# A change to a kernel

A Trainium2 kernel in raw Bass. Each change is traced through the code before it is run; then its result is given, and at the end why.

## The inputs

From the reference program:

~~~python
kernel_name = 'mk_flamingo_gated_d2_seqx_r8_74ca0c'
~~~

The reference program's inputs, by name, type and shape:

~~~text
x: float32 [128, 64, 128]
ctx_1024: float32 [128, 64, 128]
g_xattn: float32 [2]
g_ffn: float32 [2]
L0_xattn_Wq: float32 [128, 128]
L0_xattn_bq: float32 [128]
L0_xattn_Wk: float32 [128, 128]
L0_xattn_bk: float32 [128]
L0_xattn_Wv: float32 [128, 128]
L0_xattn_bv: float32 [128]
L0_xattn_Wo: float32 [128, 128]
L0_xattn_bo: float32 [128]
L0_ffn_W1: float32 [8, 128, 512]
L0_ffn_b1: float32 [8, 512]
L0_ffn_W2: float32 [8, 512, 128]
L0_ffn_b2: float32 [8, 128]
L1_xattn_W_vk: float32 [128, 128]
L1_xattn_b_vk: float32 [128]
L1_xattn_W_lk: float32 [128, 128]
L1_xattn_b_lk: float32 [128]
L1_xattn_W_vv: float32 [128, 128]
L1_xattn_b_vv: float32 [128]
L1_xattn_W_lv: float32 [128, 128]
L1_xattn_b_lv: float32 [128]
L1_ffn_gate_w: float32 [8, 128]
L1_ffn_gate_bias: float32 [8]
L1_ffn_w1: float32 [8, 128, 128]
L1_ffn_w3: float32 [8, 128, 128]
L1_ffn_w2: float32 [8, 128, 128]
L1_ffn_sw1: float32 [256, 128]
L1_ffn_sw3: float32 [256, 128]
L1_ffn_sw2: float32 [128, 256]
~~~

## The kernel

This version passes the check below. Parts that the changes do not touch are left out, as marked.

~~~python
from contextlib import ExitStack
import concourse.bass as bass
from concourse import mybir
F32 = mybir.dt.float32
F32R = mybir.dt.float32r
I32 = mybir.dt.int32
ALU = mybir.AluOpType
ACT = mybir.ActivationFunctionType
X = mybir.AxisListType.X
P = 128
D = 128
TILES = 4
CH = TILES * P
SEQ = 64
HEADS, HD = 16, 8
HH = HEADS * HEADS
E0, FJ = 8, 4
E1, SHARED = 8, 2
UNITS = SHARED + E1
# ... lines 20 to 27 left out
BLOCKS = (4, 4, 4, 4)
NC = sum(BLOCKS)
RT = 2 * P
KMAX = 2 * max(BLOCKS)
GT = KMAX + 1
NT = [2 * s + 7 for s in BLOCKS]
ROWS = (8 * GT + 7) * RT
W2C = FJ * D + FJ
FIRST = [sum(BLOCKS[:b]) for b in range(len(BLOCKS))]
LAST = [sum(BLOCKS[:b + 1]) - 1 for b in range(len(BLOCKS))]
TILE0 = [sum(NT[:b]) for b in range(len(BLOCKS))]
BLOCK_OF = [b for b, s in enumerate(BLOCKS) for _ in range(s)]
TBLOCK = [b for b, n in enumerate(NT) for _ in range(n)]
NTILES = sum(NT)
STEP, PRE, C0 = {}, {}, []
_end = -1
for _b in range(len(BLOCKS)):
    _first = max(8 * LAST[_b] + 27, _end + 1)
    PRE[_first - 1] = TILE0[_b]
    for _n in range(2 * NT[_b]):
        STEP[_first + _n] = 2 * TILE0[_b] + _n
    _end = _first + 2 * NT[_b] - 1
# ... lines 50 to 55 stand in the diff
C_LATER = {0: "xt2", 1: "sc", 2: "lv", 4: "val", 5: "att", 7: "xt3"}
def a_part(tick):
    return tick // 8 - 1, tick % 8
def c_parts(tick):
    return [(c, tick - C0[c]) for c in range(NC) if -4 <= tick - C0[c] < 8]
def d_parts(tick):
    return [(c, tick - C0[c] - 8) for c in range(NC) if 0 <= tick - C0[c] - 8 <= 8]
def has(c):
    return 0 <= c < NC
def same_block(n):
    return n + 1 < 2 * NTILES and TBLOCK[n // 2] == TBLOCK[(n + 1) // 2]
class Signal:
    def __init__(self, sem, per):
        self.sem, self.per = sem, per
    def at(self, c, k=None):
        return c * self.per + (self.per if k is None else k)
def tail_uses(tick):
    s, k = a_part(tick)
    p, r = s + 1, s - 1
# ... lines 75 to 84 stand in the diff
            order += [(None, stages[k], c) for c, k in c_parts(tick) if k in stages]
        for i, name, c in order:
            if i is None:
                i, turn = turn, 1 - turn
            count[i] += 1
# ... lines 90 to 95 stand in the diff
                  ("slot", 4 * NC), ("nt", 8), ("end", 8), ("gap", 8), ("skipped", 8), ("h", max(NT)), ("u", max(NT))):
    SM[_name] = slice(_at, _at + _n)
    _at += _n
assert _at <= CH
def build(nc, x, ctx_in, g_x, g_f, w_small, w1, w2, w13, w2u, bias_rows, bias_cols, bias2, out):
    x_v = x.rearrange("(c j p) d -> c p j d", j=TILES, p=P)
    out_v = out.rearrange("(c j p) d -> c p j d", j=TILES, p=P)
    xs = [nc.dram_tensor(f"xs{b}", (ROWS, 2 * D), F32, kind="Internal").ap() for b in range(len(BLOCKS))]
    x2d = [nc.dram_tensor(f"x2d{b}", (NT[b] * RT, D), F32, kind="Internal").ap() for b in range(len(BLOCKS))]
    w1s = nc.dram_tensor("w1s", (E0 + 1, P, 2 * FJ * P), F32, kind="Internal").ap()
    with ExitStack() as stack:
# ... lines 107 to 116 left out
        w13_hi, w13_lo = sb("w13_hi", [P, UNITS * 2 * P], F32R), sb("w13_lo", [P, UNITS * 2 * P], F32R)
        w2u_sb = sb("w2u_sb", [P, UNITS, D])
        brow, bcol = sb("brow", [P, BROWS]), sb("bcol", [P, 2])
        gates_raw, tg, tgh = sb("gates_raw", [P, 4]), sb("tg", [P, 4]), sb("tgh", [P, 1])
        ident, upper, ones = sb("ident", [P, P]), sb("upper", [P, P]), sb("ones", [P, P])
# ... lines 122 to 124 left out
        full_i, full = sb("full_i", [P, E0, KMAX], I32), sb("full", [P, E0, KMAX])
        tile_i, tile_f = sb("tile_i", [1, max(NT)], I32), sb("tile_f", [1, max(NT)])
        upto, below = sb("upto", [1, E0, E0]), sb("below", [P, E0, E0])
        before = sb("before", [P, E1, E1])
# ... lines 129 to 155 left out
        xb = [sb(f"xb{i}", [P, 2, 2 * D]) for i in range(3)]
# ... lines 157 to 159 left out
        bt_hi = [sb(f"bt_hi{i}", [P, RT], F32R) for i in range(2)]
        bt_lo = [sb(f"bt_lo{i}", [P, RT], F32R) for i in range(2)]
# ... lines 162 to 171 left out
        x3 = sb("x3", [P, TILES, D])
        xn3 = sb("xn3", [P, TILES, D])
        ut_hi, ut_lo = sb("ut_hi", [P, CH], F32R), sb("ut_lo", [P, CH], F32R)
        su, hu = sb("su", [P, 2, CH]), sb("hu", [P, 2, CH])
        xd = sb("xd", [P, TILES, D])
        lg_sum, lg, sc1, scg, bs1, gate = (sb(n, [P, TILES, E1]) for n in ("lg_sum", "lg", "sc1", "scg", "bs1", "gate"))
        lmx, lsum, lrec = (sb(n, [P, TILES]) for n in ("lmx", "lsum", "lrec"))
        cmp_gt, cmp_eq = sb("cmp_gt", [P, TILES, E1, E1]), sb("cmp_eq", [P, TILES, E1, E1])
        rank = sb("rank", [P, TILES, E1])
        ve01, nmean01, rstd01, nmr01 = (sb(f"{n}01", [P, 2, TILES]) for n in ("ve", "nmean", "rstd", "nmr"))
        stats, mv23 = sb("stats", [P, 4, TILES, 6]), sb("mv23", [P, 2, TILES, 2])
        ve23, nmean23, rstd23, nmr23 = (sb(f"{n}23", [P, 2, TILES]) for n in ("ve", "nmean", "rstd", "nmr"))
        raw = [hu[:, i, :] for i in range(2)]
        M = [bank("MA"), bank("MC")]
# ... lines 186 to 191 stand in the diff
        mx0, rec0 = (sm(n).rearrange("p (t h) -> p t h", t=TILES) for n in ("mx", "rec"))
        hle = sm("hle").rearrange("p (t n) -> p t n", t=TILES)
        slot_f = sm("slot").rearrange("p (c t) -> p c t", t=TILES)
        def tiles(b):
            return b[:, :].rearrange("p (j d) -> p j d", j=TILES)
        s_ws, s_rows, s_cols, s_g, s_w2u = (sem(f"s_{n}") for n in ("ws", "rows", "cols", "g", "w2u"))
        s_pool, s_act0, s_dve0 = sem("s_pool_consts"), sem("s_act_consts"), sem("s_dve_consts")
        PIECES = E0 + 5
        ld_raw = [signal(f"ld_raw{i}", 16) for i in range(2)]
        raw_hi, raw_lo = signal("raw_hi", 2), signal("raw_lo")
# ... lines 202 to 215 left out
        tab_s, home_s = signal("table_ready", 13), signal("homes_ready", 4 + max(BLOCKS))
# ... lines 217 to 220 left out
        pe_bt, bt_hi_s, bt_lo_s = signal("pe_bt"), signal("bt_hi_ready"), signal("bt_lo_ready")
        pe_z, relu_s = signal("pe_z", FJ), signal("relu_ready", FJ)
        pe_y, x2_s = signal("pe_y"), signal("x2_ready")
# ... lines 224 to 230 left out
        silu_s, hu_s = signal("silu_ready", UNITS), signal("hu_ready", UNITS)
        pe_f, xd_s = signal("pe_ffn1", 1 + E1), signal("xd_step", 1 + E1)
        st_out = signal("st_out", 16)
        block = stack.enter_context(nc.Block())
        def filled(eng, name, c):
            i, n = USE[name, c]
            eng.wait_ge(m_full[i], n)
            return M[i]
        def emptied(eng, name, c):
            i, n = USE[name, c]
            eng.wait_ge(m_free[i], n)
        def free_of(name, c):
            return m_free[USE[name, c][0]]
        CONV0 = 9
        def conv_piece(i):
# ... lines 246 to 248 left out
            ns = slice((i - E0) * 512, (i - E0 + 1) * 512)
# ... lines 250 to 252 left out
        def _(sp):
            def load_tile(t):
                b, i = TBLOCK[t], t - TILE0[TBLOCK[t]]
                if i == 0:
                    for r in (LAST[b] - 1, LAST[b]):
                        for st in st_xs[r % 2]:
                            sp.wait_ge(st.sem, st.at(r // 2))
                    sp.wait_ge(st_zero.sem, st_zero.at(0))
                    sp.wait_ge(st_pad.sem, st_pad.at(b))
                if t >= 3:
                    sp.wait_ge(x2_s.sem, x2_s.at(t - 3))
                u = sp.value_load(tab_u[b][0:1, i:i + 1], min_val=0, max_val=8 * GT + 6)
                sp.dma_start(xb[t % 3][:, :, :], xs[b][bass.ds(u * RT, RT)].rearrange("(k p) d -> p k d", p=P)).then_inc(ld_xb[t % 3].sem, 16)
            def load_w1(t):
                b, i = TBLOCK[t], t - TILE0[TBLOCK[t]]
                if t >= 2:
                    sp.wait_ge(pe_z.sem, pe_z.at(2 * (t - 2) + 1))
                else:
                    for k in range(4):
                        sp.wait_ge(st_w1[k].sem, 48 if k == 0 else 32)
                h = sp.value_load(tab_h[b][0:1, i:i + 1], min_val=0, max_val=E0 - 1)
                sp.dma_start(w1b[t % 2][:, :, :].bitcast(F32), w1s[bass.ds(h, 2)].rearrange("e p n -> p e n")).then_inc(ld_w1[t % 2].sem, 16)
            def load_w2(t):
                b, i = TBLOCK[t], t - TILE0[TBLOCK[t]]
                if t >= 2:
                    sp.wait_ge(pe_y.sem, pe_y.at(2 * (t - 2) + 1))
                h = sp.value_load(tab_h[b][0:1, i:i + 1], min_val=0, max_val=E0 - 1)
                sp.dma_start(w2b[t % 2][:, :, :], w2[bass.ds(h, 2)].rearrange("e p n -> p e n")).then_inc(ld_w2[t % 2].sem, 16)
                sp.dma_start(b2b[t % 2][:], bias2[bass.ds(h, 2)]).then_inc(ld_w2[t % 2].sem, 16)
            def store_x2(t):
                b, i = TBLOCK[t], t - TILE0[TBLOCK[t]]
                sp.wait_ge(x2_s.sem, x2_s.at(t))
                sp.dma_start(x2d[b][i * RT:(i + 1) * RT].rearrange("(k p) d -> p k d", p=P), x2s[t % 2][:, :, :]).then_inc(st_x2[t % 2].sem, 16)
# ... lines 286 to 298 left out
            sp.dma_start(w2u_sb[:, :, :].rearrange("p a n -> p (a n)"), w2u).then_inc(s_w2u, 16)
# ... lines 300 to 303 left out
            for tick in range(TICKS):
# ... lines 305 to 318 left out
                if 0 <= i < PIECES:
                    if i >= 2:
                        sp.wait_ge(raw_lo.sem, raw_lo.at(i - 2))
                    sp.dma_start(raw[i % 2], conv_piece(i)[0]).then_inc(ld_raw[i % 2].sem, 16)
                if 0 <= i - 2 < E0:
                    e = i - 2
                    sp.wait_ge(raw_lo.sem, raw_lo.at(e))
                    part = w1b[(e // 2) % 2][:, e % 2, :].bitcast(F32)
                    sp.dma_start(w1s[e], part).then_inc(st_w1[e % 4].sem, 16)
                    if e == 0:
                        sp.dma_start(w1s[E0], part).then_inc(st_w1[e % 4].sem, 16)
                if k == 1 and r - 1 in LAST:
                    b = BLOCK_OF[r - 1]
                    pads(b)
                if tick + 1 in PRE:
                    t = PRE[tick + 1]
                    load_tile(t)
                    load_w1(t)
                    load_w2(t)
                    load_tile(t + 1)
# ... lines 339 to 355 stand in the diff
                            filled(sp, "lv", c - 1)
                        sp.dma_start(ctx2_t[:], ctx_in[:, c * CH:(c + 1) * CH]).then_inc(ld_cc.sem, 16)
                for d in range(NC):
                    if tick == C0[d] + 17:
                        sp.wait_ge(xd_s.sem, xd_s.at(d))
                        sp.dma_start(out_v[d], xd[:]).then_inc(st_out.sem, 16)
            sp.wait_ge(st_out.sem, st_out.at(NC - 1))
        @block.gpsimd
        def _(pool):
            def consts():
                pool.memset(ident[:], 0.0).then_inc(s_pool, 1)
# ... lines 367 to 370 left out
                pool.memset(below[:], float(RT)).then_inc(s_pool, 1)
# ... lines 372 to 378 left out
                pool.affine_select(out=before[:], in_=before[:], compare_op=ALU.is_ge, fill=0.0, base=-1,
                                   pattern=[[1, E1], [-1, E1]], channel_multiplier=0).then_inc(s_pool, 1)
# ... lines 381 to 417 left out
            def times_k(a, t):
# ... lines 419 to 425 left out
                kk = kv_sb[a % 2][:, t, 0:D].rearrange("p (e d) -> p e d", e=HEADS)
# ... lines 427 to 448 left out
            def gather(c, js):
                b = BLOCK_OF[c]
                last = TILE0[b] + NT[b] - 1
# ... lines 452 to 483 left out
        def _(act):
            def weights():
# ... lines 486 to 488 left out
                act.activation(wg_high[:, 0:E1], ws[:, WG:WSMALL], ACT.Copy).then_inc(s_act0, 1)
            def normed(k, dst, src, c):
# ... lines 491 to 497 left out
                for j in range(TILES):
                    last = act.activation(dst(j), src(j), ACT.Identity, bias=nmr[:, j:j + 1], scale=rstd[:, j:j + 1])
                last.then_inc(ln_done[k].sem, 1)
            def plain(dst, name, c):
                b = filled(act, name, c)
                act.activation(dst, b[:], ACT.Copy).then_inc(free_of(name, c), 1)
            def with_bias(dst, name, c, col):
                b = filled(act, name, c)
                act.activation(dst, b[:], ACT.Identity, bias=bcol[:, col:col + 1]).then_inc(free_of(name, c), 1)
            def relus(n, js):
                t, e = n // 2, n % 2
                act.wait_ge(ld_w2[t % 2].sem, ld_w2[t % 2].at(t // 2))
                if n >= 2:
                    act.wait_ge(pe_y.sem, pe_y.at(n - 2))
                act.wait_ge(pe_z.sem, pe_z.at(n, js[-1] + 1))
                for j in js:
# ... lines 514 to 523 stand in the diff
                act.activation(sv, sv, ACT.Exp, scale=HD ** -0.5).then_inc(exp0.sem, 1)
            def unit_silu(d, u):
# ... lines 526 to 532 stand in the diff
            act.wait_ge(s_cols, 16)
            for tick in range(TICKS):
                s, k = a_part(tick)
                p, a, r = s + 1, s, s - 1
                if tick in STEP:
                    n = STEP[tick]
# ... lines 539 to 544 stand in the diff
                    exp_heads(a, 0)
                if k == 4:
                    if has(p):
                        if has(p - 1):
                            filled(act, "xt0", p - 1)
# ... lines 550 to 559 left out
                if 0 <= i < PIECES:
# ... lines 561 to 564 left out
                    act.activation(hi, raw[i % 2], ACT.Copy).then_inc(raw_hi.sem, 1)
                    act.wait_ge(raw_hi.sem, raw_hi.at(i, 1))
                    if i >= 2:
                        act.wait_ge(raw_lo.sem, raw_lo.at(i - 2))
                    act.activation(ZD[i % 2][:], hi.bitcast(F32), ACT.Copy).then_inc(raw_hi.sem, 1)
                for c, kc in c_parts(tick):
# ... lines 571 to 574 left out
                    if kc == 2:
# ... lines 576 to 578 left out
                        emptied(act, "sc", c)
                        act.activation(sc_sb[:], sc_sb[:], ACT.Exp, scale=D ** -0.5).then_inc(exp1.sem, 1)
                    if kc == 4:
                        plain(blockdiag_t[:, :, :].rearrange("p j n -> p (j n)"), "bdt", c)
                for d, kd in d_parts(tick):
                    if kd == 2 and not has(d + 1):
                        act.wait_ge(lsub.sem, lsub.at(d))
# ... lines 586 to 595 stand in the diff
                            filled(act, "xt2", c - 1)
                        normed(2, lambda j: xn2[:, j, :], lambda j: x2[c % 2][:, j, :], c)
                    if kc == 0:
                        plain(xt2[:], "xt2", c)
                    if kc == 7:
                        if has(c - 1):
                            filled(act, "xt3", c - 1)
                        normed(3, lambda j: xn3[:, j, :], lambda j: x3[:, j, :], c)
                        b = filled(act, "xt3", c)
                        if has(c - 1):
                            act.wait_ge(pe_gate.sem, pe_gate.at(c - 1))
                        act.activation(ut_hi[:], b[:], ACT.Copy).then_inc(ut_hi_s.sem, 1)
                for d, kd in d_parts(tick):
                    if 2 * kd + 1 in UNIT_IN:
                        unit_silu(d, UNIT_IN[2 * kd + 1])
# ... lines 611 to 613 left out
        def _(dve):
# ... lines 615 to 629 left out
            def norm_stats(k, src, c):
                ve, nmean = (ve01[:, k, :], nmean01[:, k, :]) if k < 2 else (ve23[:, k - 2, :], nmean23[:, k - 2, :])
                mv = sm("mv", 8 * k, 8).rearrange("p (j n) -> p j n", j=TILES) if k < 2 else mv23[:, k - 2]
                for j in range(TILES):
                    last = dve.bn_stats(stats[:, k, j, :], src(j))
                last.then_inc(ln_stats[k].sem, 1)
                dve.wait_ge(ln_stats[k].sem, ln_stats[k].at(c, 1))
                for j in range(TILES):
                    last = dve.bn_aggr(mv[:, j, :], stats[:, k, j, :])
# ... lines 639 to 733 left out
            def table(r):
                b = BLOCK_OF[r]
                n = NT[b]
                s = tab_s.sem
                bank_ = filled(dve, "totals", r)
                t_nt, t_end, t_gap = sm("nt"), sm("end"), sm("gap")
                t_h, t_u = sm("h"), sm("u")
                dve.tensor_tensor(out=t_cmp[:], in0=bank_[:, 0:E0].unsqueeze(2).broadcast_to([P, E0, KMAX]), in1=full[:], op=ALU.is_gt).then_inc(s, 1)
                dve.tensor_copy(tab_pad[b][:], bank_[0:1, 0:E0]).then_inc(free_of("totals", r), 1)
                emptied(dve, "totals", r)
                dve.wait_ge(tab_s.sem, tab_s.at(b, 1))
                dve.tensor_reduce(out=t_nt, in_=t_cmp[:], axis=X, op=ALU.add).then_inc(s, 1)
                dve.wait_ge(tab_s.sem, tab_s.at(b, 2))
                dve.tensor_tensor(out=t_cum[:], in0=t_nt[0:1, :].unsqueeze(1).broadcast_to([1, E0, E0]), in1=upto[:], op=ALU.mult).then_inc(s, 1)
                dve.tensor_scalar(t_gap, t_nt, -1.0, float(GT), ALU.mult, ALU.add).then_inc(s, 1)
                dve.wait_ge(tab_s.sem, tab_s.at(b, 4))
                dve.tensor_reduce(out=t_end[0:1, :], in_=t_cum[:], axis=X, op=ALU.add).then_inc(s, 1)
                dve.wait_ge(tab_s.sem, tab_s.at(b, 5))
                dve.tensor_tensor(out=t_ge[:, 0:n, :], in0=t_end[0:1, :].unsqueeze(1).broadcast_to([1, n, E0]),
                                  in1=tile_f[:, 0:n].unsqueeze(2).broadcast_to([1, n, E0]), op=ALU.is_le).then_inc(s, 1)
                dve.wait_ge(tab_s.sem, tab_s.at(b, 6))
                dve.tensor_reduce(out=t_h[0:1, 0:n], in_=t_ge[:, 0:n, :], axis=X, op=ALU.add).then_inc(s, 1)
                dve.tensor_tensor(out=t_gg[:, 0:n, :], in0=t_ge[:, 0:n, :], in1=t_gap[0:1, :].unsqueeze(1).broadcast_to([1, n, E0]),
                                  op=ALU.mult).then_inc(s, 1)
                dve.wait_ge(tab_s.sem, tab_s.at(b, 8))
                dve.tensor_reduce(out=t_u[0:1, 0:n], in_=t_gg[:, 0:n, :], axis=X, op=ALU.add).then_inc(s, 1)
                dve.tensor_scalar(t_h[0:1, 0:n], t_h[0:1, 0:n], float(E0 - 1), None, ALU.min).then_inc(s, 1)
                dve.wait_ge(tab_s.sem, tab_s.at(b, 10))
                dve.tensor_tensor(out=t_u[0:1, 0:n], in0=t_u[0:1, 0:n], in1=tile_f[:, 0:n], op=ALU.add).then_inc(s, 1)
                dve.tensor_copy(tab_h[b][:], t_h[0:1, 0:n]).then_inc(s, 1)
                dve.wait_ge(tab_s.sem, tab_s.at(b, 12))
                dve.tensor_copy(tab_u[b][:], t_u[0:1, 0:n]).then_inc(s, 1)
                dve.wait_ge(tab_s.sem, tab_s.at(b))
            def find_homes(r):
                b = BLOCK_OF[r]
                c0, n, h = FIRST[b], BLOCKS[b], home_s.sem
                t_gap, t_skipped = sm("gap"), sm("skipped")
                dve.tensor_tensor(out=t_skip[:], in0=t_gap.unsqueeze(1).broadcast_to([P, E0, E0]), in1=below[:], op=ALU.mult).then_inc(h, 1)
                dve.wait_ge(home_s.sem, home_s.at(b, 1))
                dve.tensor_reduce(out=t_skipped, in_=t_skip[:], axis=X, op=ALU.add).then_inc(h, 1)
                dve.wait_ge(home_s.sem, home_s.at(b, 2))
                for i in range(n):
                    dve.tensor_tensor(out=t_over[:, i, :, :], in0=oh_all[:, c0 + i, 0:TILES, :],
                                      in1=t_skipped.unsqueeze(1).broadcast_to([P, TILES, E0]), op=ALU.mult).then_inc(h, max(BLOCKS) + 1 - n if i == 0 else 1)
                dve.wait_ge(home_s.sem, home_s.at(b, 2 + max(BLOCKS)))
                dve.tensor_reduce(out=t_home[:, 0:n, :], in_=t_over[:, 0:n, :, :], axis=X, op=ALU.add).then_inc(h, 1)
                dve.wait_ge(home_s.sem, home_s.at(b, 3 + max(BLOCKS)))
                dve.tensor_tensor(out=homes[:, c0:c0 + n, :], in0=slot_f[:, c0:c0 + n, :], in1=t_home[:, 0:n, :], op=ALU.subtract).then_inc(h, 1)
# ... lines 782 to 788 stand in the diff
                    dve.wait_ge(st_x2[t % 2].sem, st_x2[t % 2].at(t // 2 - 1))
                dve.scalar_tensor_tensor(out=x2s[t % 2][:, :, :], in0=YB[:, 0:RT].rearrange("p (k d) -> p k d", k=2), scalar=tgh[:, 0:1],
                                         in1=xb[t % 3][:, :, 0:D], op0=ALU.mult, op1=ALU.add).then_inc(x2_s.sem, 1)
            def biased(row, dst, *use):
                b = filled(dve, *use)
                dve.tensor_tensor(out=dst[:], in0=tiles(b), in1=brow[:, row:row + D].unsqueeze(1).broadcast_to([P, TILES, D]),
                                  op=ALU.add).then_inc(free_of(*use), 1)
            def score_max(c):
                b = filled(dve, "sc", c)
# ... lines 798 to 800 left out
                dve.tensor_tensor(out=sc_sb[:], in0=sv, in1=mx1[:].unsqueeze(2).broadcast_to([P, TILES, SEQ]),
                                  op=ALU.subtract).then_inc(free_of("sc", c), 1)
            def score_parts(c):
                dve.wait_ge(exp1.sem, exp1.at(c))
                dve.tensor_reduce(out=sum1[:], in_=sc_sb[:], axis=X, op=ALU.add).then_inc(bd_s.sem, 1)
# ... lines 806 to 808 left out
                for h in range(2):
                    ps = slice(h * SEQ, (h + 1) * SEQ)
                    dve.tensor_tensor(out=blockdiag[ps, :, h * SEQ:(h + 1) * SEQ], in0=sc_sb[ps, :, :],
                                      in1=rec1[ps, :].unsqueeze(2).broadcast_to([SEQ, TILES, SEQ]),
                                      op=ALU.mult).then_inc(bd_s.sem, 1)
            def residual3(c):
                b = filled(dve, "att", c)
                if has(c - 1):
                    dve.wait_ge(ln_done[3].sem, ln_done[3].at(c - 1))
                    dve.wait_ge(xd_s.sem, xd_s.at(c - 1, 1))
                dve.scalar_tensor_tensor(out=x3[:], in0=tiles(b), scalar=tg[:, 1:2], in1=x2[c % 2][:], op0=ALU.mult, op1=ALU.add).then_inc(free_of("att", c), 1)
# ... lines 820 to 830 left out
            def route_tokens(d):
                r = route.sem
                dve.wait_ge(lexp.sem, lexp.at(d))
                dve.tensor_reduce(out=lsum[:], in_=lg[:], axis=X, op=ALU.add).then_inc(r, 1)
# ... lines 835 to 837 left out
                dve.tensor_tensor(out=sc1[:], in0=lg[:], in1=lrec[:].unsqueeze(2).broadcast_to([P, TILES, E1]), op=ALU.mult).then_inc(r, 1)
                dve.wait_ge(route.sem, route.at(d, 3))
                dve.tensor_tensor(out=bs1[:], in0=sc1[:], in1=brow[:, BG:BG + E1].unsqueeze(1).broadcast_to([P, TILES, E1]),
                                  op=ALU.add).then_inc(r, 1)
                dve.tensor_scalar(scg[:], sc1[:], tg[:, 3:4], None, ALU.mult).then_inc(r, 1)
# ... lines 843 to 848 left out
                dve.tensor_tensor(out=cmp_eq[:], in0=cmp_eq[:], in1=before[:].unsqueeze(1).broadcast_to([P, TILES, E1, E1]),
                                  op=ALU.mult).then_inc(r, 1)
                dve.wait_ge(route.sem, route.at(d, 8))
                dve.tensor_tensor(out=cmp_gt[:], in0=cmp_gt[:], in1=cmp_eq[:], op=ALU.add).then_inc(r, 1)
                dve.wait_ge(route.sem, route.at(d, 9))
                dve.tensor_reduce(out=rank[:], in_=cmp_gt[:], axis=X, op=ALU.add).then_inc(r, 1)
                dve.wait_ge(route.sem, route.at(d, 10))
                dve.scalar_tensor_tensor(out=gate[:], in0=rank[:], scalar=2.0, in1=scg[:], op0=ALU.is_lt, op1=ALU.mult).then_inc(r, 1)
                dve.wait_ge(route.sem, route.at(d, 11))
            def unit_gated(d, u):
                dve.wait_ge(silu_s.sem, silu_s.at(d, u + 1))
                dve.wait_ge(pe_gate.sem, pe_gate.at(d, u + 1))
                if u >= 2:
# ... lines 862 to 868 stand in the diff
                if u == 1:
# ... lines 870 to 888 stand in the diff
                p, a, r = s + 1, s, s - 1
                if k == 0:
                    if has(r):
                        head_out(r, 3)
                        head_scale(r, 1)
                    if r - 1 in LAST:
                        table(r - 1)
                        find_homes(r - 1)
                if k == 1:
                    if has(a):
                        head_scores(a, 0)
                    if has(p):
                        dve.wait_ge(ld_x.sem, ld_x.at(p))
                        norm_stats(0, lambda j: x0[:, j, :], p)
# ... lines 903 to 908 left out
                if k == 3:
                    if has(a):
                        head_scores(a, 2)
                    if has(r):
                        row = xrow[r % 2]
                        emptied(dve, "wo", r)
# ... lines 915 to 935 left out
                        queries(p)
                if k == 7:
                    if has(a):
                        head_out(a, 2)
                    if has(r):
                        pick_slots(r)
                i = tick - CONV0 - 1
                if 0 <= i < PIECES:
# ... lines 944 to 949 stand in the diff
                for c, kc in c_parts(tick):
                    if kc == -2:
                        for j in range(TILES):
# ... lines 953 to 956 left out
                    if kc == 3:
                        score_parts(c)
                for d, kd in d_parts(tick):
# ... lines 960 to 971 stand in the diff
                    if kc == 2:
                        biased(BLV, lv_sb, "lv", c)
                    if kc == 4:
                        b = filled(dve, "val", c)
                        dve.tensor_tensor(out=u_sb[:], in0=tiles(b), in1=lv_sb[:], op=ALU.add).then_inc(free_of("val", c), 1)
                    if kc == 5:
                        residual3(c)
                    if kc == 7:
                        dve.wait_ge(ut_hi_s.sem, ut_hi_s.at(c))
                        b = filled(dve, "xt3", c)
                        dve.tensor_tensor(out=ut_lo[:], in0=b[:], in1=ut_hi[:].bitcast(F32), op=ALU.subtract).then_inc(free_of("xt3", c), 1)
# ... lines 983 to 985 left out
        def _(pe):
            made = [0, 0]
            def fill(name, c):
                i, n = USE[name, c]
                made[i] += 1
                assert made[i] == n
                if n > 1:
                    pe.wait_ge(m_free[i], n - 1)
                return M[i]
            def full(name, c):
                return m_full[USE[name, c][0]]
            def transposes(bank_, src):
                for j in range(TILES):
                    last = pe.transpose(bank_[:, j * P:(j + 1) * P], src[:, j, :], ident[:])
                return last
            def by_token(bank_, t, w, width, which=range(TILES), start=True):
                for n, j in enumerate(which):
                    last = pe.matmul(bank_[:, n * width:(n + 1) * width], t[:, j * P:(j + 1) * P], ws[:, w:w + width], start=start, stop=start or j == which[-1])
                return last
            def three(dst, l_hi, l_lo, r_hi, r_lo):
                pe.matmul(dst, l_hi, r_hi, start=True, stop=False)
# ... lines 1007 to 1021 stand in the diff
                w = w1b[t % 2]
                for j in js:
                    three(ZB[j // 2][:, (j % 2) * RT:(j % 2 + 1) * RT], w[:, e, j * P:(j + 1) * P], w[:, e, 512 + j * P:512 + (j + 1) * P],
                          bt_hi[t % 2][:], bt_lo[t % 2][:]).then_inc(pe_z.sem, 1)
            def expert_out(n):
                t, e = n // 2, n % 2
                if e == 0:
                    if t > 0:
                        pe.wait_ge(x2_s.sem, x2_s.at(t - 1))
                    pe.wait_ge(ld_w2[t % 2].sem, ld_w2[t % 2].at(t // 2))
                    pe.matmul(YB[:, 0:RT], ones[0:2, :], b2b[t % 2][:].unsqueeze(1).broadcast_to([2, 2, D]), start=True, stop=False)
                pe.wait_ge(relu_s.sem, relu_s.at(n))
                for kk in range(2):
                    for f in range(FJ):
                        last = pe.matmul(YB[:, kk * P:(kk + 1) * P], hid[n % 2][:, f, kk * P:(kk + 1) * P], w2b[t % 2][:, e, f * D:(f + 1) * D],
# ... lines 1037 to 1067 stand in the diff
                    unit_out(d, UNIT_OUT[pos])
                if pos in UNIT_IN:
                    unit_in(d, UNIT_IN[pos])
            def attention(tick):
                for _, name, c in tail_uses(tick):
                    b = fill(name, c)
                    if name == "ot":
                        pe.wait_ge(o_ready.sem, o_ready.at(c))
                        transposes(b, o_sb[c % 2]).then_inc(full(name, c), 1)
                    if name == "wo":
                        emptied(pe, "ot", c)
                        pe.matmul(b[:], ones[0:1, :], brow[0:1, BO:BO + D].unsqueeze(1).broadcast_to([1, TILES, D]), start=True, stop=False)
                        by_token(b, ot, WO, D, start=False).then_inc(full(name, c), 1)
                    if name in ("kv0", "kv1"):
                        half = int(name[2])
                        pe.wait_ge(ld_ca.sem, ld_ca.at(c))
                        by_token(b, ctx_t, WKV, 2 * D, (2 * half, 2 * half + 1)).then_inc(full(name, c), 1)
                    if name == "xt0":
                        pe.wait_ge(ln_done[0].sem, ln_done[0].at(c))
                        transposes(b, xn0).then_inc(full(name, c), 1)
                    if name == "q":
                        emptied(pe, "xt0", c)
                        by_token(b, xt0, WQ, D).then_inc(full(name, c), 1)
                    if name == "rank":
# ... lines 1092 to 1096 left out
                        for j in range(TILES - 1):
                            last = pe.matmul(b[:, (j + 1) * E0:cols], ones[:], o[:, j, :].unsqueeze(1).broadcast_to([P, TILES - 1 - j, E0]),
# ... lines 1099 to 1102 left out
            def cross(name, c):
                b = fill(name, c)
                done = full(name, c)
                if name == "lg":
                    emptied(pe, "xt3", c)
                    for j in range(TILES):
                        js = slice(j * P, (j + 1) * P)
                        cols = slice(2 * j * E1, 2 * (j + 1) * E1)
                        pe.matmul(b[:, cols], ut_hi[:, js], wg_parts[:], start=True, stop=False)
                        last = pe.matmul(b[:, cols], ut_lo[:, js], wg_high[:], start=False, stop=True)
# ... lines 1113 to 1122 left out
                if name == "sc":
                    emptied(pe, "vk", c)
                    emptied(pe, "lk", c)
                    for j in range(TILES):
                        for h in range(2):
                            ts = slice(j * P + h * SEQ, j * P + (h + 1) * SEQ)
                            last = pe.matmul(b[h * SEQ:(h + 1) * SEQ, j * SEQ:(j + 1) * SEQ], vk_t[:, ts], lk_t[:, ts], start=True, stop=True)
                    last.then_inc(done, 1)
                if name == "vv":
                    by_token(b, xt2, WVV, D).then_inc(done, 1)
                if name == "lv":
                    by_token(b, ctx2_t, WLV, D).then_inc(done, 1)
                if name == "bdt":
                    pe.wait_ge(bd_s.sem, bd_s.at(c))
                    transposes(b, blockdiag).then_inc(done, 1)
                if name == "val":
                    emptied(pe, "vv", c)
                    for j in range(TILES):
                        last = pe.matmul(b[:, j * P:(j + 1) * P], blockdiag[:, j, :], vv_sb[:, j, :], start=True, stop=True)
                    last.then_inc(done, 1)
                if name == "att":
                    emptied(pe, "bdt", c)
                    emptied(pe, "val", c)
                    for j in range(TILES):
                        last = pe.matmul(b[:, j * P:(j + 1) * P], blockdiag_t[:, j, :], u_sb[:, j, :], start=True, stop=True)
                    last.then_inc(done, 1)
                if name == "xt3":
                    pe.wait_ge(ln_done[3].sem, ln_done[3].at(c))
                    transposes(b, xn3).then_inc(done, 1)
# ... lines 1152 to 1156 left out
            for tick in range(TICKS):
                s, k = a_part(tick)
                p, a, r = s + 1, s, s - 1
                if tick in STEP:
                    n = STEP[tick]
# ... lines 1162 to 1167 stand in the diff
                        cross("lg", d)
                for c, kc in c_parts(tick):
                    if kc in C_FIRST:
# ... lines 1171 to 1180 stand in the diff
                    if kc in C_LATER:
                        cross(C_LATER[kc], c)
                for d, kd in d_parts(tick):
                    unit_half(d, 2 * kd + 1)
                if tick in PRE:
                    expert_in(2 * PRE[tick], (0, 1))
def kernel(x, ctx_1024, g_xattn, g_ffn, L0_xattn_Wq, L0_xattn_bq, L0_xattn_Wk, L0_xattn_bk, L0_xattn_Wv, L0_xattn_bv,
# ... lines 1188 to 1194 left out
    a = {k: np.asarray(v) for k, v in dict(locals()).items() if k[0] == "L" or k in ("g_xattn", "g_ffn")}
# ... lines 1196 to 1224 left out
~~~

## The check

Each version is built for the chip and then run in the instruction-level simulator with its race detector on. The run must end, and the outputs must be finite and agree with the reference within bounds. A version can fail by a data race, a semaphore race, a deadlock, NaN or inf, wrong values, a read of memory that it has not written, or a refusal by the build. The simulator fills memory that was never written with NaN and refuses most reads of bytes that still belong to an earlier tile. The race detector takes semaphore waits and drains, with what follows from them, as order. Queue order serves between TensorE's matmuls and transposes, except in the row-tile case below; on another engine it does not order a compute instruction's write after an earlier compute instruction's read, whatever the distance. It also counts as data races, when nothing orders them, two engines on one PSUM bank and 32-partition quadrant, reads included; two matmuls from different row tiles of one tiling mode into one bank and quadrant; and two Pool instructions in which different Q7 cores both read or both write the same 16 partitions, the cores being counted from each operand's start partition. A wait on an engine's compute instruction covers its earlier compute instructions. Most reads of SBUF or PSUM bytes last written under another tensor's name are refused, padding included.

## Change 1, to the kernel above

~~~diff
--- before.py
+++ after.py
@@ -50,6 +50,7 @@
     for _c in range(BLOCKS[_b]):
         C0.append(max(_end + 7, C0[-1] + 8 if C0 else 8 * (NC + 1)))
 TICKS = C0[-1] + 18
+CROSS = C0[0] - 4
 UNIT_IN = {1: 0, 2: 1, 4: 2, 5: 3, 7: 4, 8: 5, 10: 6, 11: 7, 13: 8, 14: 9}
 UNIT_OUT = {pos + 2: u for pos, u in UNIT_IN.items()}
 C_FIRST = {0: "lk", 1: "vk", 2: "vv", 4: "bdt"}
@@ -75,10 +76,16 @@
     stages = {1: [(0, "ot", r)], 2: [(0, "wo", r), (1, "kv0", p)], 3: [(1, "kv1", p)], 5: [(1, "xt0", p)],
               6: [(1, "q", p), (0, "rank", r)], 7: [(0, "totals", r)] if r in LAST else []}
     return [(i, name, c) for i, name, c in stages.get(k, []) if has(c)]
+def sorted_next(tick):
+    if tick in PRE:
+        return [PRE[tick]]
+    if tick in STEP and STEP[tick] % 2 == 0 and same_block(STEP[tick] + 1):
+        return [STEP[tick] // 2 + 1]
+    return []
 def bank_uses():
     uses, count, turn = {}, [0, 0], 0
     for tick in range(TICKS):
-        order = tail_uses(tick)
+        order = [(None, "bt", t) for t in sorted_next(tick) if tick >= CROSS] + tail_uses(tick)
         for stages in (C_FIRST, C_LATER):
             if stages is C_FIRST:
                 order += [(None, "lg", d) for d, k in d_parts(tick) if k == 0]
@@ -90,6 +97,20 @@
             uses[name, c] = i, count[i]
     return uses
 USE = bank_uses()
+def unit_banks():
+    pairs, sums, last_pair, last_sum = {}, {}, {}, {}
+    for d in range(NC):
+        for pos, u in sorted(UNIT_IN.items()):
+            i = (d * UNITS + u) % 2 if C0[d] + 8 + pos // 2 > max(STEP) + 1 else 0
+            pairs[d, u] = i, last_pair.get(i)
+            last_pair[i] = d * UNITS + u
+        for pos, u in sorted(UNIT_OUT.items()):
+            if u > 0:
+                i = (d * (1 + E1) + u) % 2 if C0[d] + 8 + pos // 2 > max(STEP) + 1 else 0
+                sums[d, u] = i, last_sum.get(i)
+                last_sum[i] = d * (1 + E1) + u - 1
+    return pairs, sums
+PAIR, SUM = unit_banks()
 _at = 0
 SM = {}
 for _name, _n in (("mv", 2 * 8), ("mx", 64), ("rec", 64), ("hsum", 4), ("hle", 68), ("htr", 4),
@@ -186,6 +207,7 @@
         ZB, YB = [bank("ZB0"), bank("ZB1")], bank("YB")
         ZD, YD = [bank("ZD0"), bank("ZD1")], bank("YD")
         small = YD
+        unit_pair, unit_sums = [ZD, ZB], [YD, YB]
         def sm(name, i=0, n=None):
             at = SM[name].start + i
             return small[:, at:at + (SM[name].stop - SM[name].start if n is None else n)]
@@ -339,17 +361,19 @@
                     load_w1(t + 1)
                     load_w2(t + 1)
                     load_tile(t + 2)
-                if tick - 1 in STEP:
-                    n = STEP[tick - 1]
-                    t = n // 2
-                    if n % 2 == 1:
-                        store_x2(t)
-                        b = TBLOCK[t]
-                        if t + 3 < NTILES and TBLOCK[t + 3] == b:
-                            load_tile(t + 3)
-                        if t + 2 < NTILES and TBLOCK[t + 2] == b:
-                            load_w1(t + 2)
-                            load_w2(t + 2)
+                if tick - 2 in STEP and STEP[tick - 2] % 2 == 1:
+                    t = STEP[tick - 2] // 2
+                    store_x2(t)
+                    if t + 3 < NTILES and TBLOCK[t + 3] == TBLOCK[t]:
+                        load_tile(t + 3)
+                if tick - 1 in STEP and STEP[tick - 1] % 2 == 1:
+                    t = STEP[tick - 1] // 2
+                    if t + 2 < NTILES and TBLOCK[t + 2] == TBLOCK[t]:
+                        load_w2(t + 2)
+                if tick in STEP and STEP[tick] % 2 == 1:
+                    t = STEP[tick] // 2
+                    if t + 2 < NTILES and TBLOCK[t + 2] == TBLOCK[t]:
+                        load_w1(t + 2)
                 for c, k in c_parts(tick):
                     if k == -2:
                         if has(c - 1):
@@ -514,10 +538,14 @@
                     act.activation(hid[n % 2][:, j, :], ZB[j // 2][:, (j % 2) * RT:(j % 2 + 1) * RT], ACT.Relu,
                                    bias=w2b[t % 2][:, e, FJ * D + j:FJ * D + j + 1]).then_inc(relu_s.sem, 1)
             def sorted_high(t):
-                act.wait_ge(pe_bt.sem, pe_bt.at(t))
+                if ("bt", t) in USE:
+                    filled(act, "bt", t)
+                else:
+                    act.wait_ge(pe_bt.sem, pe_bt.at(t))
                 if t >= 2:
                     act.wait_ge(pe_z.sem, pe_z.at(2 * (t - 2) + 1))
-                act.activation(bt_hi[t % 2][:], ZB[1][:, 0:RT], ACT.Copy).then_inc(bt_hi_s.sem, 1)
+                b = M[USE["bt", t][0]] if ("bt", t) in USE else ZD[0]
+                act.activation(bt_hi[t % 2][:], b[:, 0:RT], ACT.Copy).then_inc(bt_hi_s.sem, 1)
             def exp_heads(a, pair):
                 act.wait_ge(sub0.sem, sub0.at(a, 2 * pair + 2))
                 sv = s0[:, 2 * pair:2 * pair + 2, :, :].rearrange("p t h e -> p (t h e)")
@@ -526,7 +554,7 @@
                 act.wait_ge(pe_up.sem, pe_up.at(d, u + 1))
                 if d * UNITS + u >= 2:
                     act.wait_ge(hu_s.sem, hu_s.at(d, u - 1))
-                act.activation(su[:, u % 2, :], ZD[0][:], ACT.Silu).then_inc(silu_s.sem, 1)
+                act.activation(su[:, u % 2, :], unit_pair[PAIR[d, u][0]][0][:], ACT.Silu).then_inc(silu_s.sem, 1)
             act.wait_ge(s_g, 32)
             act.activation(tg[:], gates_raw[:], ACT.Tanh).then_inc(s_act0, 1)
             weights()
@@ -539,6 +567,8 @@
                     relus(n, (2, 3))
                     if same_block(n):
                         relus(n + 1, (0, 1))
+                for t in sorted_next(tick):
+                    sorted_high(t)
                 if k == 1 and has(r):
                     plain(ot[:], "ot", r)
                 if k == 2 and has(a):
@@ -586,10 +616,6 @@
                         act.activation(lg[:], lg[:], ACT.Exp).then_inc(lexp.sem, 1)
                     if 2 * kd in UNIT_IN:
                         unit_silu(d, UNIT_IN[2 * kd])
-                if tick in STEP and STEP[tick] % 2 == 0 and same_block(STEP[tick] + 1):
-                    sorted_high(STEP[tick] // 2 + 1)
-                if tick in PRE:
-                    sorted_high(PRE[tick])
                 for c, kc in c_parts(tick):
                     if kc == -1:
                         if has(c - 1):
@@ -782,7 +808,10 @@
                 dve.wait_ge(home_s.sem, home_s.at(b))
             def sorted_low(t):
                 dve.wait_ge(bt_hi_s.sem, bt_hi_s.at(t))
-                dve.tensor_tensor(out=bt_lo[t % 2][:], in0=ZB[1][:, 0:RT], in1=bt_hi[t % 2][:].bitcast(F32), op=ALU.subtract).then_inc(bt_lo_s.sem, 1)
+                shared = ("bt", t) in USE
+                b = M[USE["bt", t][0]] if shared else ZD[0]
+                dve.tensor_tensor(out=bt_lo[t % 2][:], in0=b[:, 0:RT], in1=bt_hi[t % 2][:].bitcast(F32),
+                                  op=ALU.subtract).then_inc(free_of("bt", t) if shared else bt_lo_s.sem, 1)
             def expert_sum(t):
                 dve.wait_ge(pe_y.sem, pe_y.at(2 * t + 1))
                 if t >= 2:
@@ -862,7 +891,7 @@
                     dve.wait_ge(pe_f.sem, pe_f.at(d, max(1, u - 2)))
                 elif has(d - 1):
                     dve.wait_ge(pe_f.sem, pe_f.at(d - 1, E1 + u))
-                dve.tensor_tensor(out=hu[:, u % 2, :], in0=su[:, u % 2, :], in1=ZD[1][:], op=ALU.mult).then_inc(hu_s.sem, 1)
+                dve.tensor_tensor(out=hu[:, u % 2, :], in0=su[:, u % 2, :], in1=unit_pair[PAIR[d, u][0]][1][:], op=ALU.mult).then_inc(hu_s.sem, 1)
             def unit_sum(d, u):
                 if u == 0:
                     return
@@ -870,19 +899,20 @@
                     if has(d - 1):
                         dve.wait_ge(st_out.sem, st_out.at(d - 1))
                     dve.wait_ge(pe_f.sem, pe_f.at(d, 1))
-                    dve.scalar_tensor_tensor(out=xd[:], in0=tiles(YD), scalar=tg[:, 3:4], in1=x3[:], op0=ALU.mult, op1=ALU.add).then_inc(xd_s.sem, 1)
+                    dve.scalar_tensor_tensor(out=xd[:], in0=tiles(unit_sums[SUM[d, u][0]]), scalar=tg[:, 3:4], in1=x3[:], op0=ALU.mult, op1=ALU.add).then_inc(xd_s.sem, 1)
                     return
                 dve.wait_ge(pe_f.sem, pe_f.at(d, u))
                 dve.wait_ge(xd_s.sem, xd_s.at(d, u - 1))
+                b = unit_sums[SUM[d, u][0]]
                 for j in range(TILES):
-                    last = dve.scalar_tensor_tensor(out=xd[:, j, :], in0=YD[:, j * P:(j + 1) * P], scalar=gate[:, j, u - SHARED:u - SHARED + 1],
+                    last = dve.scalar_tensor_tensor(out=xd[:, j, :], in0=b[:, j * P:(j + 1) * P], scalar=gate[:, j, u - SHARED:u - SHARED + 1],
                                                     in1=xd[:, j, :], op0=ALU.mult, op1=ALU.add)
                 last.then_inc(xd_s.sem, 1)
             def unit_half(d, pos):
-                if pos in UNIT_OUT:
-                    unit_sum(d, UNIT_OUT[pos])
-                if pos in UNIT_IN:
-                    unit_gated(d, UNIT_IN[pos])
+                if pos - 1 in UNIT_OUT:
+                    unit_sum(d, UNIT_OUT[pos - 1])
+                if pos - 1 in UNIT_IN:
+                    unit_gated(d, UNIT_IN[pos - 1])
             consts()
             for tick in range(TICKS):
                 s, k = a_part(tick)
@@ -944,6 +974,8 @@
                     lo = conv_piece(i)[2]
                     dve.wait_ge(raw_hi.sem, raw_hi.at(i))
                     dve.tensor_tensor(out=lo, in0=raw[i % 2], in1=ZD[i % 2][:], op=ALU.subtract).then_inc(raw_lo.sem, 1)
+                if tick - 1 in STEP and STEP[tick - 1] % 2 == 1:
+                    expert_sum(STEP[tick - 1] // 2)
                 for d, kd in d_parts(tick):
                     if kd == 0:
                         logits_max(d)
@@ -960,12 +992,8 @@
                     unit_half(d, 2 * kd)
                     if kd == 2:
                         route_tokens(d)
-                if tick in STEP and STEP[tick] % 2 == 0 and same_block(STEP[tick] + 1):
-                    sorted_low(STEP[tick] // 2 + 1)
-                if tick in PRE:
-                    sorted_low(PRE[tick])
-                if tick in STEP and STEP[tick] % 2 == 1:
-                    expert_sum(STEP[tick] // 2)
+                for t in sorted_next(tick):
+                    sorted_low(t)
                 for c, kc in c_parts(tick):
                     if kc == 1:
                         score_max(c)
@@ -1007,15 +1035,24 @@
                 pe.matmul(dst, l_lo, r_hi, start=False, stop=False)
                 return pe.matmul(dst, l_hi, r_lo, start=False, stop=True)
             def sorted_t(t):
+                if ("bt", t) in USE:
+                    b, done = fill("bt", t), full("bt", t)
+                else:
+                    b = ZD[0]
+                    pe.wait_ge(raw_lo.sem, raw_lo.at(PIECES - 1))
+                    if t > 0:
+                        pe.wait_ge(bt_lo_s.sem, bt_lo_s.at(t - 1))
+                    done = pe_bt.sem
                 pe.wait_ge(ld_xb[t % 3].sem, ld_xb[t % 3].at(t // 3))
-                if t > 0:
-                    pe.wait_ge(relu_s.sem, relu_s.at(2 * t - 2 if TBLOCK[t] == TBLOCK[t - 1] else 2 * t - 1))
                 for kk in range(2):
-                    last = pe.transpose(ZB[1][:, kk * P:(kk + 1) * P], xb[t % 3][:, kk, D:2 * D], ident[:])
-                last.then_inc(pe_bt.sem, 1)
+                    last = pe.transpose(b[:, kk * P:(kk + 1) * P], xb[t % 3][:, kk, D:2 * D], ident[:])
+                last.then_inc(done, 1)
             def expert_in(n, js):
                 t, e = n // 2, n % 2
-                pe.wait_ge(bt_lo_s.sem, bt_lo_s.at(t + 1 if e == 1 and js[0] == 2 and same_block(n) else t))
+                if ("bt", t) in USE:
+                    emptied(pe, "bt", t)
+                else:
+                    pe.wait_ge(bt_lo_s.sem, bt_lo_s.at(t))
                 pe.wait_ge(ld_w1[t % 2].sem, ld_w1[t % 2].at(t // 2))
                 if n > 0:
                     pe.wait_ge(relu_s.sem, relu_s.at(n - 1, js[-1] + 1))
@@ -1037,31 +1074,33 @@
                                          start=False, stop=(e == 1 and kk == 1 and f == FJ - 1))
                 last.then_inc(pe_y.sem, 1)
             def unit_in(d, u):
+                pair, earlier = PAIR[d, u]
                 for i, (old, done) in enumerate(((silu_s, pe_up), (hu_s, pe_gate))):
-                    if d * UNITS + u > 0:
-                        pe.wait_ge(old.sem, old.at(d, u))
+                    if earlier is not None:
+                        pe.wait_ge(old.sem, earlier + 1)
+                    elif pair == 1:
+                        pe.wait_ge(relu_s.sem, relu_s.at(2 * NTILES - 1))
                     ns = slice((2 * u + i) * P, (2 * u + i + 1) * P)
-                    three(ZD[i][:], w13_hi[:, ns], w13_lo[:, ns], ut_hi[:], ut_lo[:]).then_inc(done.sem, 1)
+                    three(unit_pair[pair][i][:], w13_hi[:, ns], w13_lo[:, ns], ut_hi[:], ut_lo[:]).then_inc(done.sem, 1)
             def unit_out(d, u):
                 if u == 0:
                     return
-                if u == 1:
-                    if has(d - 1):
-                        pe.wait_ge(xd_s.sem, xd_s.at(d - 1))
-                    else:
-                        pe.wait_ge(home_s.sem, home_s.at(len(BLOCKS) - 1))
-                    pe.wait_ge(hu_s.sem, hu_s.at(d, SHARED))
-                    for j in range(TILES):
-                        js = slice(j * P, (j + 1) * P)
-                        for v in range(SHARED):
-                            last = pe.matmul(YD[:, js], hu[:, v, js], w2u_sb[:, v, :], start=(v == 0), stop=(v == SHARED - 1))
-                    last.then_inc(pe_f.sem, 1)
-                    return
-                pe.wait_ge(xd_s.sem, xd_s.at(d, u - 1))
+                i, earlier = SUM[d, u]
+                b = unit_sums[i]
+                if earlier is not None:
+                    pe.wait_ge(xd_s.sem, earlier + 1)
+                elif i == 0:
+                    pe.wait_ge(home_s.sem, home_s.at(len(BLOCKS) - 1))
+                else:
+                    pe.wait_ge(x2_s.sem, x2_s.at(NTILES - 1))
                 pe.wait_ge(hu_s.sem, hu_s.at(d, u + 1))
                 for j in range(TILES):
                     js = slice(j * P, (j + 1) * P)
-                    last = pe.matmul(YD[:, js], hu[:, u % 2, js], w2u_sb[:, u, :], start=True, stop=True)
+                    if u == 1:
+                        for v in range(SHARED):
+                            last = pe.matmul(b[:, js], hu[:, v, js], w2u_sb[:, v, :], start=(v == 0), stop=(v == SHARED - 1))
+                    else:
+                        last = pe.matmul(b[:, js], hu[:, u % 2, js], w2u_sb[:, u, :], start=True, stop=True)
                 last.then_inc(pe_f.sem, 1)
             def unit_half(d, pos):
                 if pos in UNIT_OUT:
@@ -1162,6 +1201,8 @@
                     expert_in(n, (2, 3))
                     if same_block(n):
                         expert_in(n + 1, (0, 1))
+                for t in sorted_next(tick):
+                    sorted_t(t)
                 attention(tick)
                 for d, kd in d_parts(tick):
                     if kd == 0:
@@ -1171,10 +1212,6 @@
                         cross(C_FIRST[kc], c)
                 for d, kd in d_parts(tick):
                     unit_half(d, 2 * kd)
-                if tick in STEP and STEP[tick] % 2 == 0 and same_block(STEP[tick] + 1):
-                    sorted_t(STEP[tick] // 2 + 1)
-                if tick in PRE:
-                    sorted_t(PRE[tick])
                 if tick in STEP:
                     expert_out(STEP[tick])
                 for c, kc in c_parts(tick):
~~~

### Trace

1. The hunks in order.
 - `CROSS = C0[0] - 4`: a new constant.
 - `sorted_next` and `bank_uses`: the transposed expert input "bt" enters the rotation of `M[0]`/`M[1]` from tick `CROSS` on, with turn `None`, ahead of `tail_uses`.
 - `unit_banks`, `PAIR`, `SUM`, `unit_pair`, `unit_sums`: late units alternate between ZD/ZB and YD/YB.
 - SP: `store_x2`/`load_tile` move to two ticks after an odd step, `load_w2` stays one tick after it, `load_w1` moves into its tick.
 - ACT: `sorted_high` reads `M[i]` or `ZD[0]`, and moves directly behind `relus`. `unit_silu` reads the pair.
 - DVE: `sorted_low` frees the M bank or raises `bt_lo_s`. Unit work shifts one half-position. `expert_sum` runs one tick later.
 - PE: `sorted_t` moves before `attention`. `expert_in`, `unit_in` and `unit_out` get new waits.

2. The tick tables. NC=16, each NT is 2*4+7=15, NTILES=60, LAST=[3,7,11,15].
 - Block 0: `_first = max(8*3+27, 0)` = 51, steps 51..80.
 - Block 1: max(83, 81) = 83, steps 83..112.
 - Block 2: max(115, 113) = 115, steps 115..144, n = 60..89.
 - Block 3: max(147, 145) = 147, steps 147..176.
 - PRE ticks are 50, 82, 114 and 146.
 - `C0[0] = max(87, 8*17)` = 136, then 144, 152 and so on. CROSS is 132.
 - d parts start at tick 144.

3. Early "bt", on `ZD[0]`. Does the conversion stage still hold the bank? `pe.wait_ge(raw_lo.sem, raw_lo.at(PIECES - 1))` waits for the last DVE read of `ZD[i % 2]`. Between tiles, `bt_lo_s.at(t - 1)` covers both readers: DVE reads after `bt_hi_s`, hence after ACT. Tiles 0..39 use this path (tile 39 comes from tick 131, n=76), so `bt_lo_s` reaches 40 and no printed line waits beyond that. Closed.

4. `bt_hi[t % 2]` and `bt_lo[t % 2]`. Could ACT overwrite them while tile t-2 is still in use? `sorted_high` waits `pe_z.at(2 * (t - 2) + 1)`, which is all four groups of that tile's second expert. DVE follows through `bt_hi_s`. Closed. Since "bt" leaves `ZB[1]`, `expert_in` no longer needs the wait for tile t+1. Its `relu_s.at(n - 1, js[-1] + 1)` still guards ZB.

5. The moved loads. `load_w1(t + 2)` in the tick of step 2t+1 waits `pe_z.at(2t+1)`, raised by PE at that tick's start. `load_w2(t + 2)` waits `pe_y.at(2t+1)`, which follows the relus that read the bias columns. `load_tile(t + 3)` waits `x2_s.at(t)`, raised one tick after the step by the delayed `expert_sum`. `sorted_t(t + 3)` comes at step 2t+4, one tick after that load is issued. YB: `expert_out` waits `x2_s.at(t - 1)` before its first matmul. Closed.

6. First units. `unit_in` for d=0, u=0 has `earlier` None and pair 0, so it has no wait of its own. ZD[1] was last read in the conversion, waited on by `sorted_t`. ZD[0] was last read by `sorted_low(39)`, and `expert_in` of tile 39 waited `bt_lo_s.at(39)` earlier on PE. Pair 1 first waits for the last relus, and YB for `x2_s.at(NTILES - 1)`. Closed.

7. The M rotation from tick 132. Which ticks carry a "bt"? Tick 133 has n=78, giving t=40. Ticks 135, 137, 139 and 141 give 41, 42, 43 and 44. Tick 143 has n=88, and `same_block(89)` compares tile 44 with 45, two blocks, so it gives none. That makes five. Before tick 133 no use has turn `None`, so `turn` is 0 there.
 - 133: bt40 on M[0]. 134: rank(14), fixed on M[0]. 135: bt41 on M[1].
 - 136: lk M[0], xt2 M[1].
 - 137: bt42 M[0], ot(15) fixed M[0], vk M[1], sc M[0].
 - 138: wo fixed M[0], vv M[1], lv M[0].
 - 139: bt43 M[1].
 - 140: bdt M[0], val M[1].
 - 141: bt44 M[0], att M[1].
 - 142: rank(15) fixed M[0].
 - 143: totals(15) fixed M[0], then xt3(0).
 
 Fourteen turning uses precede xt3(0), so it lands on M[0], directly behind totals(15). Before the change nine preceded it (lk, xt2, vk, sc, vv, lv, bdt, val, att), so it landed on M[1].

8. Does the PE order agree with this list? PE runs `sorted_t`, then `attention`, `lg`, C_FIRST and C_LATER, as `bank_uses` does, so `assert made[i] == n` holds. The fill of xt3(0) executes `pe.wait_ge(m_free[i], n - 1)`, so it needs totals(15) freed.

9. Who frees totals(15)? `dve.tensor_copy(tab_pad[b][:], bank_[0:1, 0:E0]).then_inc(free_of("totals", r), 1)` inside `table(r)`. The printed call is `if r - 1 in LAST: table(r - 1)` under `if k == 0`. For r-1=15, r=16 and s=17, which is tick 144.

10. What does DVE wait for before tick 144? At tick 143, c=0 has kc = 143-136 = 7, and DVE runs `dve.wait_ge(ut_hi_s.sem, ut_hi_s.at(c))`, then `filled(dve, "xt3", c)`. ACT raises `ut_hi_s` only after its own `filled(act, "xt3", c)`. Could any other increment satisfy them? `m_full[0]` reaches xt3's count only through PE's transposes of xt3(0), which wait on m_free[0] for totals(15). m_free[0] cannot get that count elsewhere, because later uses of the bank are not filled yet.

11. The cycle: PE at tick 143 (xt3 fill) waits for DVE's `table(15)` at tick 144. DVE at tick 143 waits for ACT's `ut_hi_s`, and ACT waits for PE's xt3. Each engine runs its own stream in program order; the Trainium skill's architecture page has the engines synchronise only through semaphores, so nothing lets DVE reach `table(15)` first. It holds on every schedule. The earlier totals (3, 7, 11) fall before tick 132, where M[0] has no such follower.

12. Other rotation ticks. bt43 and bt44 follow vv and bdt. The release of bdt is the printed `plain` of tick 140. The releases of vv, wo and rank are in lines left out, so nothing is claimed of them. Logits at kd=0 fall on ticks 144+8d, never a "bt" tick.

13. Weighing. The new "bt" chain, the weight loads and the unit banks show no unordered access in the printed lines. The five added uses flip the parity, putting xt3(0) behind totals(15) on M[0], and that closes a wait cycle at tick 143, before any output is stored. The forecast is a deadlock among PE, ACT and DVE.

Verdict before the run: it deadlocks (chance of passing: 4 in 100).

### Result

The version deadlocked.

~~~text
DeadlockException: Deadlock detected!
simulate(): machine quiescent with 6 timeline(s) still parked — deadlock:
  Core 0: ACT waits for PE, PE waits for ACT.
  Core 0: ACT is stuck at I-6685 (Activation, kernel.py:633): ma_full (Sem116) is 59 and must be >= 60. PE I-16191 (Matmult, kernel.py:1027) would add 1, but comes 4 instructions after I-16187, where PE is stuck; 90 more instructions would add to it.
  Core 0: PE is stuck at I-16187 (EventSemaphore, just before kernel.py:1027): ma_free (Sem118) is 58 and must be >= 59. ACT I-6698 (Activation, kernel.py:530) would add 1, but comes 9 instructions after I-6685, where ACT is stuck; 91 more instructions would add to it.
  Core 0: DVE is stuck at I-9907 (EventSemaphore, just before kernel.py:1010): ut_hi_ready (Sem182) is 0 and must be >= 1. ACT I-6685 (Activation, kernel.py:633) would add 1, but ACT is stuck at it; 15 more instructions would add to it.
  Core 0: PL is stuck at I-4857 (EventSemaphore, just before kernel.py:439): ln_stats3 (Sem123) is 3 and must be >= 6. DVE I-10053 (BNStats, kernel.py:660) would add 1, but comes 91 instructions after I-9907, where DVE is stuck; 44 more instructions would add to it.
  Core 0: SP is stuck at I-3041 (TensorLoad, kernel.py:311): table_ready (Sem154) is 39 and must be >= 52. DVE I-9910 (TensorTensor, kernel.py:767) would add 1, but comes 2 instructions after I-9907, where DVE is stuck; 12 more instructions would add to it.
~~~

## Trying a fix

Steps 7 to 11 found it: PE I-16187 needs `ma_free` 59, the release of totals(15), made by the copy in `table(15)` behind DVE's stuck I-9907. ACT I-6698 is merely a later adder. Totals belongs on `M[1]`, with its former wait for rank's release kept.

~~~diff
--- before.py
+++ after.py
@@ -75,5 +75,5 @@
     p, r = s + 1, s - 1
     stages = {1: [(0, "ot", r)], 2: [(0, "wo", r), (1, "kv0", p)], 3: [(1, "kv1", p)], 5: [(1, "xt0", p)],
-              6: [(1, "q", p), (0, "rank", r)], 7: [(0, "totals", r)] if r in LAST else []}
+              6: [(1, "q", p), (0, "rank", r)], 7: [(1, "totals", r)] if r in LAST else []}
     return [(i, name, c) for i, name, c in stages.get(k, []) if has(c)]
 def sorted_next(tick):
@@ -1128,4 +1128,6 @@
                         emptied(pe, "xt0", c)
                         by_token(b, xt0, WQ, D).then_inc(full(name, c), 1)
+                    if name == "totals":
+                        emptied(pe, "rank", c)
                     if name == "rank":
                         o = oh[c]
~~~

At tick 143 totals(15) follows att(0) on `M[1]`, and xt3(0) follows rank(15) on `M[0]`, likely freed by `pick_slots(15)`. At tick 144 lg(0) waits for totals, which DVE frees first. Earlier totals follow q and precede kv0, two ticks behind `table`. The turn sequence is unchanged. The new risk is a left-out line that names a bank directly, or a fault after tick 143 that the deadlock hid; both seem less likely than a pass. Chance of passing: 82 in 100.

The patched version passed the check.

The pass confirms that the tick 143 cycle is gone and that no fault behind it stops the simulator; the patched version was not run on a chip. The patch cures the fault. `emptied(pe, "rank", c)` keeps an old order that no run tested alone, so its need is unproven. In the patched version lg(0) waits for the copy in `table(15)`, as it already did before the change, when both used `M[0]`. An initial `turn` of 1, not tried, would also put xt3(0) on `M[1]`.

## Why change 1 failed

The deciding rule comes from the code: `fill` refills a bank only after its former use is freed. The Trainium skill's architecture page gives each engine its own stream, synchronised only through semaphores, so a chip would hang too (not run). Before the change nine turning uses put xt3(0) on `M[1]`, away from totals(15), and the next use of `M[0]`, lg(0), came a tick later, behind DVE's release.

The trace in hindsight. The forecast was right. Steps 7 to 11 decided it and hold: the parity count, then the release by `table(15)` at tick 144. Step 12 left the releases of vv, wo and rank open because their lines are left out. The value 58 of `ma_free` settles it for wo and rank: every `M[0]` use before totals(15) had been freed. vv lies on `M[1]`, about which the message prints nothing. The simulator pass of the patched version shows no second fault there; what steps 3 to 6 closed remains unrefuted.

To carry over. When uses are added to a rotation of shared banks, recount which bank every later use gets, and check that the release of the use before it comes, on its engine, ahead of any wait that depends on the new fill.
